# A change to a kernel

A Trainium2 kernel in raw Bass. Each change is traced through the code before it is run; then its result is given, and at the end why.

## The inputs

From the reference program:

~~~python
kernel_name = 'mk_flamingo_gated_d4_seqx_r8_5f686c'
~~~

The reference program's inputs, by name, type and shape:

~~~text
x: float32 [8, 128, 512]
ctx_4096: float32 [8, 128, 512]
mask_BxSxS2_bk0: bool [8, 128, 128]
g_xattn: float32 [4]
g_ffn: float32 [4]
L0_xattn_position_bias: float32 [32, 128, 128]
L0_xattn_ln_weight: float32 [512]
L0_xattn_w_q: float32 [4096, 512]
L0_xattn_w_k: float32 [4096, 512]
L0_xattn_w_v: float32 [4096, 512]
L0_xattn_w_out: float32 [512, 4096]
L0_ffn_W_base: float32 [512, 512]
L0_ffn_b_base: float32 [512]
L0_ffn_W_router: float32 [8, 512]
L0_ffn_A_stack: float32 [8, 16, 512]
L0_ffn_B_stack: float32 [8, 512, 16]
L1_xattn_Wq: float32 [1536, 512]
L1_xattn_Wk: float32 [384, 512]
L1_xattn_Wv: float32 [384, 512]
L1_xattn_Wo: float32 [512, 1536]
L1_ffn_W_base: float32 [512, 512]
L1_ffn_b_base: float32 [512]
L1_ffn_W_gate: float32 [8, 512]
L1_ffn_A: float32 [8, 16, 512]
L1_ffn_B: float32 [8, 512, 16]
L2_xattn_Wq: float32 [512, 512]
L2_xattn_bq: float32 [512]
L2_xattn_Wk: float32 [512, 512]
L2_xattn_bk: float32 [512]
L2_ffn_weight_q: int32 [512, 512]
L2_ffn_scale: float32 [512, 8]
L2_ffn_zp: float32 [512, 8]
L2_ffn_bias: float32 [512]
L3_xattn_Wq: float32 [512, 512]
L3_xattn_bq: float32 [512]
L3_xattn_Wk: float32 [512, 128]
L3_xattn_bk: float32 [128]
L3_xattn_Wv: float32 [512, 128]
L3_xattn_bv: float32 [128]
L3_xattn_Wo: float32 [512, 512]
L3_xattn_bo: float32 [512]
L3_ffn_w_gate: float32 [256, 512]
L3_ffn_s_wgate: float32 [256]
L3_ffn_w_up: float32 [256, 512]
L3_ffn_s_wup: float32 [256]
L3_ffn_w_down: float32 [512, 256]
L3_ffn_s_wdown: float32 [512]
L3_ffn_inv_gate: float32 [512]
L3_ffn_inv_up: float32 [512]
L3_ffn_inv_inter: float32 [256]
~~~

## The kernel

This version passes the check below. Parts that the changes do not touch are left out, as marked.

~~~python
from contextlib import ExitStack
import concourse.bass as bass
from concourse import mybir
F32 = mybir.dt.float32
F32R = mybir.dt.float32r
BF16 = mybir.dt.bfloat16
U8 = mybir.dt.uint8
U32 = mybir.dt.uint32
I32 = mybir.dt.int32
ALU = mybir.AluOpType
ACT = mybir.ActivationFunctionType
AX_X = mybir.AxisListType.X
P = 128
NB = 8
# ... lines 15 to 22 left out
NHP = H0 // 2
# ... lines 24 to 40 left out
UNITS = 12
PASSES = ((0, 0), (0, 1), (1, 0))
def build(nc, A, out):
    with ExitStack() as ctx:
        sems = {}
        def S(name):
            if name not in sems:
                sems[name] = ctx.enter_context(nc.semaphore(name))
            return sems[name]
# ... lines 50 to 264 left out
        def _(sp):
# ... lines 266 to 269 left out
            def load_bias(n, par):
                if not (isinstance(n, int) and n < 2):
                    sp.wait_ge(S("s_added"), 4 * (n - 1))
                sp.dma_start(pbias[:, par], A["pbias"][n].rearrange("h q k -> q h k")).then_inc(S(f"pb{par}_ld"), 16)
# ... lines 274 to 289 left out
            def step(n, par):
# ... lines 291 to 294 left out
                load_bias(n + 1, 1 - par)
            with sp.Fori(0, (NHP - 2) // 2) as it:
                step(2 * it + 1, 1)
                step(2 * it + 2, 0)
            load_w("v", NHP - 1)
            load_w("o", NHP - 1)
            sp.wait_ge(S("pj"), UNITS * (NHP - 1) + 4)
# ... lines 302 to 312 left out
            sp.wait_ge(S("pj"), UNITS * NHP)
# ... lines 314 to 368 left out
        def _(pool):
# ... lines 370 to 391 left out
            with pool.Fori(0, NHP - 2) as p:
                weights(p)
            split("v", NHP - 1)
            split("o", NHP - 2)
            split("o", NHP - 1)
# ... lines 397 to 471 left out
                    if u in (0, 2):
                        add_bias(L3X, i, tb["x3"], (u // 2,))
                    if u == 1 and not last:
                        rsqrt(NPAIR * (L3X - 1) + i + 1)
                    if u == 3 and not first:
                        f3_rsqrt(i - 1)
                    if u >= G3 and not first:
                        f3_smooth(i - 1, (u - G3) // 2, u % 2)
                    if u >= G3 and last:
                        c = u - G3
                        pool.wait_ge(S("wf_hi"), c + 2)
                        e = pool.tensor_tensor(wg3p[1][:, c, :], wg3[:, c, :], wg3p[0][:, c, :].bitcast(F32), ALU.subtract)
                        if c == DC - 1:
                            e.then_inc(S("wf_lo"), 1)
            x3_pool(0, True, False)
            with pool.Fori(1, NPAIR - 1) as i:
                x3_pool(i, False, False)
            x3_pool(NPAIR - 1, False, True)
            f3_rsqrt(NPAIR - 1)
            for j in range(2):
                for w in range(2):
                    f3_smooth(NPAIR - 1, j, w)
            def f3_add(i):
                for j in range(2):
                    pool.wait_ge(S("f3_yd"), 2 * i + j + 2)
                    pool.tensor_tensor(x_res[:, 2 * i + j, :], x_res[:, 2 * i + j, :], yd[:, j, :], ALU.add).then_inc(S("res"), 1)
            pairs(pool, f3_add)
        @block.scalar
        def _(act):
            def context_chunk(c):
                act.wait_ge(S(f"c{c}_loaded"), 16)
                act.activation(cT[0][:, c, :], c_raw[:, c, :], ACT.Copy).then_inc(S("c_hi"), 1)
            def round_w(m, n, used, count):
                act.wait_ge(S(f"w{m}_ld"), 16 * (n + 1))
                if used:
                    act.wait_ge(S(used), count)
                act.activation(w_part[m][0][:], w_stage[m][:], ACT.Copy).then_inc(S(f"w{m}_hi"), 1)
            def store_unit(p, par, u, order):
                act.wait_ge(S("pj"), UNITS * p + order + 1)
                src = bank(order if isinstance(p, int) and p == 0 and order < 4 else order % 2)
                if u < 8:
                    t = qT if u < 4 else kT
                    h, half = (u % 4) // 2, u % 2
                    act.activation(t[:, par, h, half * 512:(half + 1) * 512], src, ACT.Copy).then_inc(S("pj_out"), 1)
                else:
                    v = u - 8
                    act.activation(vA[:, par, 2 * v:2 * v + 2, :], src.rearrange("p (b n) -> p b n", b=2),
                                   ACT.Copy).then_inc(S("pj_out"), 1)
            round_w("k", 0, None, 0)
            for c in range(DC):
                context_chunk(c)
            round_w("v", 0, None, 0)
            act.wait_ge(S("c_lo"), DC)
            for u in range(4, 8):
                store_unit(0, 0, u, u - 4)
            round_w("q", 0, None, 0)
            for u in range(8, 12):
                for b in (2 * (u - 8), 2 * (u - 8) + 1):
                    act.wait_ge(S("xw_ready"), b + 1)
                    act.activation(xT[0][:, :, b * P:(b + 1) * P], xw[b % 4], ACT.Copy).then_inc(S("x_hi"), 1)
                store_unit(0, 0, u, u - 4)
            act.wait_ge(S("g_loaded"), 48)
            act.activation(gates[:], gates[:], ACT.Tanh).then_inc(S("gates_ready"), 1)
            round_w("k", 1, "pj", 4)
            act.wait_ge(S("xr_used"), NB)
            for u in range(3):
                store_unit(0, 0, u, u + 8)
            round_w("q", 1, "pj", 12)
            store_unit(0, 0, 3, 11)
            def exps(p, g):
                act.wait_ge(S("m_ready"), 4 * p + g + 1)
                for t in range(4):
                    e = act.activation(sA[:, g % 2, t, :], sA[:, g % 2, t, :], ACT.Exp, bias=nmA[:, g % 2, t:t + 1],
                                       scale=-1.0, accum_out=smA[:, g % 2, t:t + 1])
                e.then_inc(S("e_done"), 1)
            def store_pT(p, g):
                act.wait_ge(S("tp"), 4 * p + g + 1)
                act.activation(pTA[:, g % 2, :], bank(4), ACT.Copy).then_inc(S("pT_ready"), 1)
            def store_at(p, g):
# ... lines 551 to 566 stand in the diff
                store_at(p, 0)
                unit(3)
                store_pT(p, 1)
                unit(4)
# ... lines 571 to 578 stand in the diff
                unit(6)
                exps(p, 3)
                store_at(p, 2)
                unit(7)
                store_pT(p, 3)
                unit(8)
                store_at(p, 3)
                unit(9)
                if last_q:
# ... lines 588 to 598 stand in the diff
                    src, t = bank(j).rearrange("p (c t) -> p c t", c=DC), slice(j * P, (j + 1) * P)
                    if L in WHOLE:
                        act.activation(xnT[:, :, t], src, ACT.Copy).then_inc(S("xnT_ready"), 1)
                    if L in PARTS:
                        act.activation(xnTp[0][:, :, t], src, ACT.Copy).then_inc(S("xnT_hi"), 1)
            def high(part, raw, name):
                act.activation(part[:], raw, ACT.Copy).then_inc(S(name + "_hi"), 1)
            def context_high(n):
                act.wait_ge(S("cT_ld"), 16 * (n + 1))
                high(cTpp[0], cTp[:], "cT")
            def store_next(L, i, last):
                store_xnT(L + 1 if last else L, 0 if last else i + 1)
            def ffn_act(L):
                second = int(L == L1F)
                def body(i, last):
                    for j in range(2):
                        act.wait_ge(S("ffn_top"), NB * second + 2 * i + j + 1)
                        act.activation(e2[:, j, :], m8[:, j, 0:1], ACT.Exp, bias=m8[:, j, 1:2], scale=-1.0)\
                           .then_inc(S("ffn_e2"), 1)
                    for j in range(2):
                        act.wait_ge(S("ffn_hst"), NB * second + 2 * i + j + 1)
                        act.activation(hsT[:, j, :], bank(2 + j)[:, 256:256 + P], ACT.Copy).then_inc(S("ffn_hsT"), 1)
                    store_next(L, i, last)
                return body
            def x1_act(i, last):
                for c in range(NCH):
                    act.wait_ge(S("k1_mm"), NCH * i + c + 1)
                    src = bank(2 + c).rearrange("p (s b t) -> p b s t", s=2, b=2)
                    act.activation(k1[:, c].rearrange("p b (s t) -> p b s t", s=2), src[0:HD1], ACT.Copy)
                    act.activation(k1[c * BLK:(c + 1) * BLK, G1 - 1].rearrange("p b (s t) -> p b s t", s=2), src[HD1:P],
                                   ACT.Copy).then_inc(S("k1_ready"), 1)
                def queries(kv, c0, c1):
                    act.wait_ge(S("q1_mm"), 8 * i + 2 * kv + c0 // 2 + 1)
                    src = bank(6 + c0 // 2).rearrange("p (c t) -> p c t", c=2)
                    act.activation(q1[:, kv % 2, c0:c1, :], src[0:HD1, 0:c1 - c0], ACT.Copy, scale=float(HD1) ** -0.5)
                    for c in range(c0, c1):
                        e = act.activation(q1[c * BLK:(c + 1) * BLK, kv % 2, G1 - 1, :], src[HD1:P, c - c0], ACT.Copy,
                                           scale=float(HD1) ** -0.5)
                    e.then_inc(S("q1_ready"), 1)
                def probs(kv, b):
                    act.wait_ge(S("x1_max"), 8 * i + 2 * kv + b + 1)
                    s = banks2[1 + b][:].rearrange("p a (h k) -> p (a h) k", h=2)
                    for h in range(G1):
                        e = act.activation(p1[:, b, h, :], s[:, h, :], ACT.Exp, bias=nm[:, b, h:h + 1],
                                           accum_out=sm[:, b, h:h + 1])
                        if h % 2:
                            e.then_inc(S("x1_e"), 1)
                def probsT(kv, b):
                    for t in range(2):
                        act.wait_ge(S("x1_tp"), 2 * (8 * i + 2 * kv + b) + t + 1)
                        act.activation(pT1[:, t, :], bank(t), ACT.Copy).then_inc(S("x1_pT_hi"), 1)
                queries(0, 0, 2)
                queries(0, 2, NCH)
                def attended(kv, b):
                    act.wait_ge(S("x1_pv"), 8 * i + 2 * kv + b + 1)
                    src, t = bank(2 + 2 * b).rearrange("p (h t) -> p h t", h=G1), slice(b * P, (b + 1) * P)
                    act.activation(at1[0:HD1, NCH * kv:NCH * kv + NCH, t], src[0:HD1, 0:NCH], ACT.Copy)
                    if b == 1:
                        for c in range(NCH):
                            e = act.activation(at1[HD1:P, NCH * kv + c, t], src[c * BLK:(c + 1) * BLK, G1 - 1], ACT.Copy)
                        e.then_inc(S("x1_at1"), 1)
                for kv in range(KV1):
                    probs(kv, 0)
                    probs(kv, 1)
                    for b in range(2):
                        probsT(kv, b)
                        if kv + 1 < KV1:
                            queries(kv + 1, 2 * b, min(2 * b + 2, NCH))
                        attended(kv, b)
                if not last:
                    context_high(i + 1)
                store_next(L1X, i, last)
            def x2_queries(i):
                for c in range(DC):
                    if c % 2 == 0:
                        act.wait_ge(S("q2_mm"), 2 * i + c // 2 + 1)
                    e = act.activation(q2[:, c, :], bank(2 + c // 2)[:, (c % 2) * PT2:(c % 2 + 1) * PT2], ACT.Identity,
                                       bias=bq2[:, c:c + 1], scale=float(D) ** -0.5)
# ... lines 677 to 775 left out
        def _(pe):
            pe.sem_inc(S("o_done"), 1)
            pe.wait_ge(S("const_ready"), 1)
            def unit(p, par, u, order):
                if not (isinstance(p, int) and p == 0):
                    pe.wait_ge(S("pj_out"), UNITS * p + order - 1)
# ... lines 782 to 786 left out
                    h, half = (u % 4) // 2, u % 2
                    n = 0
                    for c in range(DC):
                        for l, r in PASSES:
                            mm = pe.matmul(dst, w[l][:, c, h * P:(h + 1) * P], t[r][:, c, half * 512:(half + 1) * 512],
                                           start=n == 0, stop=n == 3 * DC - 1)
                            n += 1
                else:
                    for k in range(2):
                        b, n = 2 * (u - 8) + k, 0
                        for c in range(DC):
                            for l, r in PASSES:
                                mm = pe.matmul(dst[:, k * PT2:(k + 1) * PT2], cT[l][:, c, b * P:(b + 1) * P],
                                               wv_["v"][r][:, c, :], start=n == 0, stop=n == 3 * DC - 1)
                                n += 1
                mm.then_inc(S("pj"), 1)
            pe.wait_ge(S("wk_lo"), 1)
            for c in range(DC):
                pe.wait_ge(S("c_lo"), c + 1)
                for u in range(4):
                    h, half = u // 2, u % 2
                    for n, (l, r) in enumerate(PASSES):
                        mm = pe.matmul(bank(u), wv_["k"][l][:, c, h * P:(h + 1) * P],
                                       cT[r][:, c, half * 512:(half + 1) * 512], start=c == 0 and n == 0,
                                       stop=c == DC - 1 and n == len(PASSES) - 1)
                    if c == DC - 1:
                        mm.then_inc(S("pj"), 1)
            for u in range(8, 12):
                for b in (2 * (u - 8), 2 * (u - 8) + 1):
                    pe.wait_ge(S("xr_ready"), b + 1)
                    if b >= 2:
                        pe.wait_ge(S("xw_ready"), b - 1)
                    for c in range(DC):
                        mm = pe.transpose(bank(4 + b % 2)[:, c * P:(c + 1) * P], xr[:, b, c * P:(c + 1) * P], ident[:])
                    mm.then_inc(S("xr_used"), 1)
                if u == 8:
                    pe.wait_ge(S("wv_lo"), 1)
                unit(0, 0, u, u - 4)
            pe.wait_ge(S("wq_lo"), 1)
            for u in range(4):
                pe.wait_ge(S("x_split"), NB // 2 * (u % 2 + 1))
                unit(0, 0, u, u + 8)
            def head_pair(p, par, hold=False, last=False):
                def proj_unit(u):
                    if u % 4 == 0:
                        pe.wait_ge(S(f"w{'qkv'[u // 4]}_lo"), p + 2)
                    unit(p + 1, 1 - par, u, u)
                def scores(g):
                    if g == 2:
                        pe.wait_ge(S("pj_out"), UNITS * (p + 1))
                    for t in range(4):
                        b = 4 * (g % 2) + t
                        mm = pe.matmul(bank(2 + g % 2)[:, t * P:(t + 1) * P], qT[:, par, g // 2, b * P:(b + 1) * P],
                                       kT[:, par, g // 2, b * P:(b + 1) * P], start=True, stop=True)
                    mm.then_inc(S("s_done"), 1)
                def turn(g):
                    pe.wait_ge(S("p_ready"), 4 * p + g + 1)
                    for t in range(4):
                        mm = pe.transpose(bank(4)[:, t * P:(t + 1) * P], sA[:, g % 2, t, :], ident[:])
                    mm.then_inc(S("tp"), 1)
                def attend(g):
                    pe.wait_ge(S("pT_ready"), 4 * p + g + 1)
                    pe.wait_ge(S("at_lo"), 4 * p + g + 1)
                    for t in range(4):
                        b = 4 * (g % 2) + t
                        mm = pe.matmul(bank(5)[:, t * P:(t + 1) * P], vA[:, par, b, (g // 2) * P:(g // 2 + 1) * P],
                                       pTA[:, g % 2, t * P:(t + 1) * P], start=True, stop=True)
                    mm.then_inc(S("pv"), 1)
                def out_products(p, b0, b1):
                    for b in range(b0, b1):
                        if isinstance(p, int) and p == NHP - 1 and b >= 2:
                            pe.wait_ge(S("res"), b - 1)
                        else:
                            pe.wait_ge(S("o_added"), NB * p + b + 1)
                        n = 0
                        for h in range(2):
                            for l, r in PASSES:
                                mm = pe.matmul(bank(6 + b % 2), atT[l][:, h, b * P:(b + 1) * P], wo_[r][:, h, :],
# ... lines 865 to 894 stand in the diff
                proj_unit(0)
                proj_unit(1)
                turn(0)
                proj_unit(2)
                attend(0)
                proj_unit(3)
                scores(2)
                turn(1)
                proj_unit(4)
                attend(1)
                proj_unit(5)
                scores(3)
                turn(2)
                proj_unit(6)
                attend(2)
                proj_unit(7)
                turn(3)
                proj_unit(8)
                attend(3)
# ... lines 914 to 920 stand in the diff
                head_pair(2 * it + 1, 1)
            head_pair(NHP - 2, 0, hold=True)
            head_pair(NHP - 1, 1, last=True)
            def turn_half(L, i, j):
                pe.wait_ge(S("xn_ready"), NB * (L - 1) + 2 * i + j + 1)
                for c in range(DC):
                    mm = pe.transpose(bank(j)[:, c * P:(c + 1) * P], xn[:, j, c * P:(c + 1) * P], ident[:])
                mm.then_inc(S("tr"), 1)
            def turn_xn(L, i):
                for j in range(2):
                    turn_half(L, i, j)
            def turn_next(L, i, last):
                turn_xn(L + 1 if last else L, 0 if last else i + 1)
            def wait_xnT(L, i, j):
                pe.wait_ge(S("xnT_ready"), NB * WHOLE[L] + 2 * i + j + 1)
            def wait_parts(L, i, j):
                pe.wait_ge(S("xnT_lo"), NB * PARTS[L] + 2 * i + j + 1)
            def split_product(dst, w, x, c0=0, c1=DC):
                for c in range(c0, c1):
                    for n, (l, r) in enumerate(PASSES):
                        mm = pe.matmul(dst, w(l, c), x(r, c), start=c == 0 and n == 0,
                                       stop=c == DC - 1 and n == len(PASSES) - 1)
                return mm
            def ffn_pe(L, f):
                w, second = ffn[f], int(L == L1F)
                def body(i, last):
                    for j in range(2):
                        wait_xnT(L, i, j)
                        for c in range(DC):
                            mm = pe.matmul(bank(2 + j)[:, 0:NE + P], xnT[:, c, j * P:(j + 1) * P], w["ra"][:, c, :],
                                           start=c == 0, stop=c == DC - 1)
                        mm.then_inc(S("ffn_ra"), 1)
                    for j in range(2):
                        pe.wait_ge(S("res"), NB * L + 2 * i + j - 1)
                        for c in range(DC):
                            pe.matmul(bank(4 + j), xnT[:, c, j * P:(j + 1) * P], w["base"][:, c, :],
                                      start=c == 0, stop=False)
                    for j in range(2):
                        pe.wait_ge(S("ffn_hs"), NB * second + 2 * i + j + 1)
                        pe.transpose(bank(2 + j)[:, 256:256 + P], hs[:, j, :], ident[:]).then_inc(S("ffn_hst"), 1)
                    turn_next(L, i, last)
                    for j in range(2):
                        pe.wait_ge(S("ffn_hsT"), NB * second + 2 * i + j + 1)
                        pe.matmul(bank(4 + j), hsT[:, j, :], w["up"][:], start=False, stop=True).then_inc(S("ffn_out"), 1)
                pe.wait_ge(S("ffn_ld"), 64 * (second + 1))
                pairs_ahead(pe, body)
            def x1_pe(i, last):
                wait_parts(L1X, i, 1)
                for s, t in ((1, xnTp), (0, cTpp)):
                    if s == 0:
                        pe.wait_ge(S("cT_lo"), i + 1)
                    for n in range(NCH):
                        if s == 1 and n == 2:
                            pe.wait_ge(S("res"), NB * L1X)
                        mm = split_product(bank(2 + n)[:, s * PT2:(s + 1) * PT2], lambda l, c: wk1[l][:, c, n * P:(n + 1) * P],
                                           lambda r, c: t[r][:, c, :])
                        if s == 0:
                            mm.then_inc(S("k1_mm"), 1)
                def queries(kv, k0, k1, c0=0, c1=DC):
                    for k in range(k0, k1):
                        n = (NCH * kv + k) * P
                        mm = split_product(bank(6 + k // 2)[:, (k % 2) * PT2:(k % 2 + 1) * PT2],
                                           lambda l, c: wq1[l][:, c, n:n + P], lambda r, c: xnTp[r][:, c, :], c0, c1)
                        if k > 0 and c1 == DC:
                            mm.then_inc(S("q1_mm"), 1)
                pe.wait_ge(S("res"), NB * L1X + 2 * i)
                pe.wait_ge(S("wq1_lo"), 1)
                queries(0, 0, NCH)
                for s, t in enumerate((cTpp, xnTp)):
                    for b in range(2):
                        if 2 * b + s < NCH:
                            pe.wait_ge(S("k1_lo"), NCH * i + 2 * b + s + 1)
                        mm = split_product(bank(2 + 2 * b + s)[:, 0:KV1 * HD1], lambda l, c: t[l][:, c, b * P:(b + 1) * P],
                                           lambda r, c: wv1[r][:, c, :])
                        mm.then_inc(S("v1_mm"), 1)
                def scores(kv, b):
                    q, k = (q1[:, kv % 2], q1_lo[:, kv % 2]), (k1[:, kv], k1_lo[kv])
                    for h in range(G1):
                        if h % 2 == 0 and b == 0:
                            pe.wait_ge(S("q1_lo"), 8 * i + 2 * kv + h // 2 + 1)
                        for n, (l, r) in enumerate(PASSES):
                            mm = pe.matmul(bank(2 + 2 * b + h // 2)[:, (h % 2) * PT2:(h % 2 + 1) * PT2],
                                           q[l][:, h, b * P:(b + 1) * P], k[r][:, b, :], start=n == 0,
                                           stop=n == len(PASSES) - 1)
                    mm.then_inc(S("x1_s"), 1)
                def turn(kv, b):
                    n = 8 * i + 2 * kv + b
                    pe.wait_ge(S("x1_p"), n + 1)
                    for s in range(2):
                        for h in range(G1):
                            mm = pe.transpose(bank(s)[:, h * P:(h + 1) * P], p1[:, b, h, s * P:(s + 1) * P], ident[:])
                        mm.then_inc(S("x1_tp"), 1)
# ... lines 1013 to 1030 left out
                for kv in range(KV1):
                    for b in range(2):
# ... lines 1033 to 1036 left out
                        scores(kv, b)
# ... lines 1038 to 1044 left out
                    for b in range(2):
                        turn(kv, b)
# ... lines 1047 to 1117 left out
            def x3_pe(i, first, last):
# ... lines 1119 to 1125 left out
                def scores(u):
                    j, g = u // G3, u % G3
                    for half in range(2):
                        pe.matmul(banks2[2 - u % 2][:, half, :], q3[:, g, j * P:(j + 1) * P],
                                  kbd[:, j, 4 * half:4 * half + 4, :], start=True, stop=True).then_inc(S("x3_s"), 1)
                def turn(u):
                    for half in range(2):
                        pe.wait_ge(S(f"x3_p{half}"), U3 * i + u + 1)
                        for h in range(4):
                            mm = pe.transpose(bank(half)[:, h * P:(h + 1) * P], p3[:, u % 3, 4 * half + h, :], ident[:])
                        mm.then_inc(S("x3_tp"), 1)
# ... lines 1137 to 1150 left out
                scores(0)
                pe.wait_ge(S("q3_ready"), 2 * i + 2)
                scores(1)
                if not first:
                    x3_project(i - 1, 1)
                for u in range(U3):
                    turn(u)
                    if u + 2 < U3:
                        scores(u + 2)
# ... lines 1160 to 1232 left out
        def _(dve):
            dve.sem_inc(S("at_lo"), 1)
# ... lines 1235 to 1254 left out
                                     op1=ALU.mult).then_inc(S("a_var"), 1)
            dve.wait_ge(S("a_rstd"), 1)
            for b in range(NB):
                dve.tensor_scalar(xr[:, b, :], x_res[:, b, :], mv[:, b, 0:1], rr[:, b:b + 1], ALU.subtract,
                                  ALU.mult).then_inc(S("xr_ready"), 1)
            dve.wait_ge(S("g_loaded"), 48)
            def x_lo(b):
                dve.wait_ge(S("x_hi"), b + 1)
                dve.tensor_tensor(xT[1][:, :, b * P:(b + 1) * P], xw[b % 4], xT[0][:, :, b * P:(b + 1) * P].bitcast(F32),
                                  ALU.subtract).then_inc(S("x_split"), 1)
            for b in range(NB):
                dve.wait_ge(S("xr_used"), b + 1)
                if b >= 4:
                    dve.wait_ge(S("x_split"), b - 3)
                dve.tensor_tensor(xw[b % 4], bank(4 + b % 2).rearrange("p (c t) -> p c t", c=DC),
                                  ln_w[:].unsqueeze(2).to_broadcast([P, DC, P]), ALU.mult).then_inc(S("xw_ready"), 1)
                if b >= 1:
                    x_lo(b - 1)
            x_lo(NB - 1)
            dve.wait_ge(S("m_loaded"), 16)
            dve.tensor_scalar(madd[:], mask_raw, -1.0, BIG, ALU.add, ALU.mult)
            dve.wait_ge(S("a_rstd"), 2)
            for b in range(NB):
                dve.tensor_scalar(x_res[:, b, :], x_res[:, b, :], mv[:, b, 0:1], rstd[:, b:b + 1], ALU.subtract, ALU.mult)
            dve.drain()
            dve.wait_ge(S("wq_hi"), 2)
            dve.tensor_tensor(w_part["q"][1][:], w_stage["q"][:], w_part["q"][0][:].bitcast(F32),
                              ALU.subtract).then_inc(S("wq_lo"), 1)
            def ln_stats(b0, k=0, done="var_ready", j0=0):
                for j in range(j0, 2):
                    dve.bn_stats(stat[:, k + j, :], x_res[:, b0 + j, :])
                dve.drain()
                for j in range(2):
                    dve.bn_aggr(mv[:, k + j, :], stat[:, k + j, :])
                dve.drain()
                dve.tensor_scalar(ve[:, k:k + 2], mv[:, k:k + 2, 1], EPS, None, ALU.add).then_inc(S(done), 1)
            def ln_apply(n, b0):
                dve.wait_ge(S("rstd_ready"), n + 1)
                if not (isinstance(n, int) and n == 0):
                    dve.wait_ge(S("tr"), 2 * n)
                for j in range(2):
                    dve.tensor_scalar(xn[:, j, :], x_res[:, b0 + j, :], mv[:, j, 0:1], rstd[:, j:j + 1],
                                      ALU.subtract, ALU.mult).then_inc(S("xn_ready"), 1)
            def head_pair(p, par, it, hold=False, last=False):
                def scores(g):
                    s, h, hb = sA[:, g % 2], g // 2, g % 2
                    if g == 0:
                        dve.wait_ge(S(f"pb{par}_ld"), 16 * (it + 1))
                    dve.wait_ge(S("s_done"), 4 * p + g + 1)
                    dve.tensor_tensor(s, bank(2 + g % 2).rearrange("p (t k) -> p t k", t=4),
                                      pbias[:, par, h, :].unsqueeze(1).to_broadcast([P, 4, P]), ALU.add)\
                       .then_inc(S("s_added"), 1)
                    dve.drain()
                    for t in range(4):
                        e = dve.tensor_tensor_reduce(out=s[:, t, :], in0=s[:, t, :], in1=madd[:, 4 * hb + t, :], scale=-1.0,
                                                     scalar=0.1 * BIG, op0=ALU.add, op1=ALU.min,
                                                     accum_out=nmA[:, g % 2, t:t + 1])
                    e.then_inc(S("m_ready"), 1)
                def norm(g):
                    dve.wait_ge(S("e_done"), 4 * p + g + 1)
                    dve.tensor_scalar(rsA[:, g % 2], smA[:, g % 2], SUM_FLOOR, None, ALU.max)
                    dve.drain()
                    dve.reciprocal(rsA[:, g % 2], rsA[:, g % 2])
                    dve.drain()
                    for t in range(4):
                        e = dve.tensor_scalar(sA[:, g % 2, t, :], sA[:, g % 2, t, :], rsA[:, g % 2, t:t + 1], None, ALU.mult)
                    e.then_inc(S("p_ready"), 1)
                def rest(g):
                    dve.wait_ge(S("at_hi"), 4 * p + g + 1)
                    at = slice((g % 2) * 512, (g % 2 + 1) * 512)
                    dve.tensor_tensor(atT[1][:, g // 2, at], bank(5), atT[0][:, g // 2, at].bitcast(F32), ALU.subtract)\
                       .then_inc(S("at_lo"), 1)
                def add_out(p, b):
                    dve.wait_ge(S("o_done"), NB * p + b + 2)
                    dve.tensor_tensor(x_res[:, b, :], bank(6 + b % 2), x_res[:, b, :], ALU.add).then_inc(S("o_added"), 1)
                if last:
                    scores(0)
                    scores(1)
# ... lines 1333 to 1351 stand in the diff
                    norm(0)
                    for g in range(1, 4):
                        scores(g)
                        norm(g)
                        rest(g - 1)
                if last:
                    def begin_sum(b):
                        dve.scalar_tensor_tensor(out=x_res[:, b, :], in0=x_res[:, b, :], scalar=gates[:, 0:1],
                                                 in1=x_raw[:, b, :], op0=ALU.mult, op1=ALU.add)
                    dve.wait_ge(S("x_again"), 32)
                    for b in range(NB // 2):
                        begin_sum(b)
                    rest(3)
                    for b in range(NB // 2, NB):
                        begin_sum(b)
                    dve.drain()
                    for b in range(NB):
                        dve.wait_ge(S("o_done"), NB * p + b + 2)
                        dve.scalar_tensor_tensor(out=x_res[:, b, :], in0=bank(6 + b % 2), scalar=gates[:, 0:1],
                                                 in1=x_res[:, b, :], op0=ALU.mult, op1=ALU.add).then_inc(S("res"), 1)
                        if b == 3:
                            ln_stats(0)
                        if b == 5:
                            ln_apply(0, 0)
                else:
                    rest(3)
                    if not hold:
                        for b in range(NB):
                            add_out(p, b)
            with dve.Fori(0, (NHP - 2) // 2) as it:
                head_pair(2 * it, 0, it)
                head_pair(2 * it + 1, 1, it)
            head_pair(NHP - 2, 0, (NHP - 2) // 2, hold=True)
            dve.wait_ge(S("gates_ready"), 1)
            dve.wait_ge(S("tb_ld"), 48)
            for k, g in (("f0", 4), ("f1", 5), ("f2", 6)):
                e = dve.tensor_scalar(tb[k][:], tb[k][:], gates[:, g:g + 1], None, ALU.mult)
            e.then_inc(S("tb_ready"), 1)
            head_pair(NHP - 1, 1, (NHP - 2) // 2, last=True)
            def next_stats(i):
                ln_stats(2 * i + 2 if not isinstance(i, int) else (2 * i + 2) % NB)
            def next_apply(L, i):
                ln_apply(NPAIR * (L - 1) + i + 1, 2 * i + 2 if not isinstance(i, int) else (2 * i + 2) % NB)
            def part_lo(L, i, j):
                if L in PARTS:
                    dve.wait_ge(S("xnT_hi"), NB * PARTS[L] + 2 * i + j + 1)
                    t = slice(j * P, (j + 1) * P)
                    dve.tensor_tensor(xnTp[1][:, :, t], bank(j).rearrange("p (c t) -> p c t", c=DC),
                                      xnTp[0][:, :, t].bitcast(F32), ALU.subtract).then_inc(S("xnT_lo"), 1)
            def next_lo(L, i, last):
                for j in range(2):
                    part_lo(L + 1 if last else L, 0 if last else i + 1, j)
            def update(i, j, src, gate, add):
                dve.scalar_tensor_tensor(out=x_res[:, 2 * i + j, :], in0=src, scalar=gates[:, gate:gate + 1], in1=add,
                                         op0=ALU.mult, op1=ALU.add).then_inc(S("res"), 1)
            def ffn_dve(L, gate, scaling):
                second = int(L == L1F)
                def body(i, last):
                    next_stats(i)
                    for j in range(2):
                        dve.wait_ge(S("ffn_ra"), NB * second + 2 * i + j + 1)
                        dve.tensor_copy(lg[:, j, :], bank(2 + j)[:, 0:NE])
                    dve.drain()
                    for j in range(2):
                        dve.max(m8[:, j, :], lg[:, j, :]).then_inc(S("ffn_top"), 1)
                    dve.drain()
                    for j in range(2):
                        dve.max_index(i8[:, j, :], m8[:, j, :], lg[:, j, :])
                    dve.drain()
                    dve.tensor_copy(idxf[:], i8[:, :, 0:2])
                    dve.wait_ge(S("ffn_e2"), NB * second + 2 * i + 2)
                    dve.tensor_scalar(tw[:, :, 2:3], e2[:], 1.0, None, ALU.add)
                    dve.drain()
                    dve.reciprocal(tw[:, :, 0:1], tw[:, :, 2:3])
                    dve.drain()
                    dve.tensor_tensor(tw[:, :, 1:2], tw[:, :, 0:1], e2[:], ALU.mult)
                    dve.drain()
                    for j in range(2):
# ... lines 1430 to 1454 left out
            def x1_dve(i, last):
# ... lines 1456 to 1487 left out
                def norm(kv, b):
                    for h in range(G1):
                        if h % 2 == 0:
                            dve.wait_ge(S("x1_e"), 2 * (8 * i + 2 * kv + b) + h // 2 + 1)
                            dve.reciprocal(rs[:, b, h:h + 2], sm[:, b, h:h + 2])
                            dve.drain()
                        e = dve.tensor_scalar(p1[:, b, h, :], p1[:, b, h, :], rs[:, b, h:h + 1], None, ALU.mult)
                    e.then_inc(S("x1_p"), 1)
# ... lines 1496 to 1506 left out
                for kv in range(KV1):
                    row_max(kv, 0)
                    row_max(kv, 1)
                    norm(kv, 0)
                    norm(kv, 1)
# ... lines 1512 to 1756 left out
def kernel(**inputs):
# ... lines 1758 to 1760 left out
    I = {k: np.asarray(v) for k, v in inputs.items()}
# ... lines 1762 to 1765 left out
    def heads(w):
        return w.reshape(NHP, 2 * P, DC, P).transpose(0, 3, 2, 1).reshape(NHP, P, DC * 2 * P)
# ... lines 1768 to 1774 left out
    arrays = {
# ... lines 1776 to 1778 left out
        "pbias": I["L0_xattn_position_bias"].reshape(NHP, 2, P, P), "ln_w": columns(I["L0_xattn_ln_weight"]),
        "w0q": heads(I["L0_xattn_w_q"]), "w0k": heads(I["L0_xattn_w_k"]), "w0v": heads(I["L0_xattn_w_v"]),
        "w0o": I["L0_xattn_w_out"].T.reshape(NHP, 2, P, D).transpose(0, 2, 1, 3).reshape(NHP, P, 2 * D),
# ... lines 1782 to 1809 left out
~~~

## The check

Each version is built for the chip and then run in the instruction-level simulator with its race detector on. The run must end, and the outputs must be finite and agree with the reference within bounds. A version can fail by a data race, a semaphore race, a deadlock, NaN or inf, wrong values, a read of memory that it has not written, or a refusal by the build. The simulator fills memory that was never written with NaN and refuses most reads of bytes that still belong to an earlier tile. The race detector takes semaphore waits and drains, with what follows from them, as order. Queue order serves between TensorE's matmuls and transposes, except in the row-tile case below; on another engine it does not order a compute instruction's write after an earlier compute instruction's read, whatever the distance. It also counts as data races, when nothing orders them, two engines on one PSUM bank and 32-partition quadrant, reads included; two matmuls from different row tiles of one tiling mode into one bank and quadrant; and two Pool instructions in which different Q7 cores both read or both write the same 16 partitions, the cores being counted from each operand's start partition. A wait on an engine's compute instruction covers its earlier compute instructions. Most reads of SBUF or PSUM bytes last written under another tensor's name are refused, padding included.

## Change 1, to the kernel above

~~~diff
--- before.py
+++ after.py
@@ -551,16 +551,14 @@
                 act.wait_ge(S("pv"), 4 * p + g + 1)
                 act.activation(atT[0][:, g // 2, (g % 2) * 512:(g % 2 + 1) * 512], bank(5), ACT.Copy)\
                    .then_inc(S("at_hi"), 1)
-            def head_pair(p, par, proj, last_q):
+            def head_pair(p, par, last_q):
                 def unit(u):
-                    if proj:
-                        store_unit(p + 1, 1 - par, u, u)
+                    store_unit(p + 1, 1 - par, u, u)
+                exps(p, 0)
                 unit(0)
-                exps(p, 0)
                 unit(1)
-                if proj:
-                    round_w("v", p + 1, "pj", UNITS * p + 12)
-                    round_w("o", p, "o_done", NB * p + 1)
+                round_w("v", p + 1, "pj", UNITS * p + 12)
+                round_w("o", p, "o_done", NB * p + 1)
                 store_pT(p, 0)
                 unit(2)
                 exps(p, 1)
@@ -571,8 +569,6 @@
                 exps(p, 2)
                 store_at(p, 1)
                 unit(5)
-                if not proj:
-                    round_w("o", p, "o_done", NB * p + 1)
                 if last_q:
                     round_w("q", p + 2, "pj", UNITS * (p + 1) + 4)
                 store_pT(p, 2)
@@ -588,11 +584,25 @@
                     round_w("k", p + 2, "pj", UNITS * (p + 1) + 8)
                 unit(10)
                 unit(11)
+            def last_pair(p):
+                exps(p, 0)
+                exps(p, 1)
+                store_pT(p, 0)
+                exps(p, 2)
+                store_at(p, 0)
+                store_pT(p, 1)
+                exps(p, 3)
+                store_at(p, 1)
+                store_pT(p, 2)
+                round_w("o", p, "o_done", NB * p + 1)
+                store_at(p, 2)
+                store_pT(p, 3)
+                store_at(p, 3)
             with act.Fori(0, (NHP - 2) // 2) as it:
-                head_pair(2 * it, 0, True, True)
-                head_pair(2 * it + 1, 1, True, True)
-            head_pair(NHP - 2, 0, True, False)
-            head_pair(NHP - 1, 1, False, False)
+                head_pair(2 * it, 0, True)
+                head_pair(2 * it + 1, 1, True)
+            head_pair(NHP - 2, 0, False)
+            last_pair(NHP - 1)
             def store_xnT(L, i):
                 for j in range(2):
                     act.wait_ge(S("tr"), NB * (L - 1) + 2 * i + j + 1)
@@ -865,30 +875,32 @@
                                                start=n == 0, stop=n == 5)
                                 n += 1
                         mm.then_inc(S("o_done"), 1)
-                def wait_out(p):
-                    pe.wait_ge(S("at_lo"), 4 * p + 5)
+                def wait_out(p, n):
+                    pe.wait_ge(S("at_lo"), 4 * p + (5 if n == NB else 4))
                     pe.wait_ge(S("wo_lo"), p + 1)
                 pe.wait_ge(S("pj_out"), UNITS * (p + 1) - 2)
                 if last:
                     scores(0)
                     scores(1)
-                    wait_out(p - 1)
+                    wait_out(p - 1, NB)
                     out_products(p - 1, 0, 3)
                     turn(0)
+                    scores(2)
                     out_products(p - 1, 3, 4)
                     attend(0)
-                    scores(2)
+                    turn(1)
                     out_products(p - 1, 4, 6)
-                    turn(1)
-                    out_products(p - 1, 6, 8)
+                    scores(3)
+                    out_products(p - 1, 6, NB)
                     attend(1)
-                    scores(3)
                     turn(2)
                     attend(2)
                     turn(3)
                     attend(3)
-                    wait_out(p)
-                    out_products(p, 0, NB)
+                    wait_out(p, NB // 2)
+                    out_products(p, 0, NB // 2)
+                    wait_out(p, NB)
+                    out_products(p, NB // 2, NB)
                     return
                 scores(0)
                 scores(1)
@@ -914,7 +926,7 @@
                 for u in range(9, 12):
                     proj_unit(u)
                 if not hold:
-                    wait_out(p)
+                    wait_out(p, NB)
                     out_products(p, 0, NB)
             with pe.Fori(0, (NHP - 2) // 2) as it:
                 head_pair(2 * it, 0)
@@ -1333,19 +1345,19 @@
                     add_out(p - 1, 0)
                     norm(0)
                     add_out(p - 1, 1)
+                    norm(1)
                     add_out(p - 1, 2)
-                    norm(1)
+                    scores(2)
                     add_out(p - 1, 3)
-                    scores(2)
                     rest(0)
                     add_out(p - 1, 4)
+                    norm(2)
                     add_out(p - 1, 5)
-                    norm(2)
+                    scores(3)
                     add_out(p - 1, 6)
                     add_out(p - 1, 7)
-                    scores(3)
+                    norm(3)
                     rest(1)
-                    norm(3)
                     rest(2)
                 else:
                     scores(0)
~~~

### Trace

1. The hunks in order.
- ACT `head_pair`: drops `proj`, puts `exps(p, 0)` ahead of `unit(0)`, and makes the "v" and "o" rounding unconditional. It touches sA, smA, banks 0/1, `m_ready`, `e_done`, `pj_out`.
- ACT: removes the late `if not proj` round.
- ACT: adds `last_pair`, with all four `exps`, `store_pT`, `store_at` and one `round_w("o")`. It touches sA, pTA, atT[0], banks 4 and 5.
- PE: `wait_out(p, n)` now waits for at_lo 4p+5 or 4p+4. The last pair reorders `scores(2)`, `turn(1)`, `scores(3)` and splits the final out_products into halves (banks 2 to 7).
- PE: the ordinary call becomes `wait_out(p, NB)`.
- - DVE last pair: `norm` and `scores` move around the `add_out`s and `rest`s.

2. ACT loop pair: can `exps(p, 0)` before `unit(0)` block? It needs m_ready 4p+1, from DVE `scores(0)`, which needs s_done 4p+1. PE issues `scores(0)` after `pe.wait_ge(S("pj_out"), UNITS * (p + 1) - 2)`. For p=0 that is 10, and ACT stored all 12 units in its preamble. For p=1 it is 22, stored during pair 0. DVE reaches `scores(0)` after the previous pair's `add_out`s, whose products PE queues before this pair's scores. Those need wo_lo p, whose `round_w("o", p-1)` ACT did one pair earlier. Nothing here needs unit 0 of this pair, so no cycle arises. The hidden `weights` loop on Pool is not judged; the round order k/v/o/q on ACT is unchanged.

3. Hazards of that move. exps(p,0) writes smA[0], last read in norm(p-1,2), which precedes the DVE `scores(0)` that increments m_ready. `unit(0)` writes qT[1-par] after waiting pj 12(p+1)+1, a PE matmul that follows pair p-1's score reads. Bank 0 is read only after that same wait, and PE's later unit waits on pj_out. These are covered.

4. The removed `proj` branches: the only remaining callers are `head_pair(2 * it, 0, True)`, `(2 * it + 1, 1, True)` and `head_pair(NHP - 2, 0, False)`, all of which had `proj` True. `last_pair` keeps the "o" round, with the same o_done NB*p+1 wait.

5. Deadlock in the last pair, p = NHP-1. The o_done offset is 1 (`pe.sem_inc(S("o_done"), 1)`) and at_lo has 1 from DVE. o_added's starting value is left out. An offset of 2 is what the passing waits `NB * p + b + 1` imply, since block 0 could never start otherwise; block b then waits for add_out(b-2), the last user of its bank.
- PE: scores 0, 1; at_lo 4p+1 comes from DVE rest(p-1,3). Products 0, 1, 2 run; 2 needs add_out(0), which DVE does right after scores 0, 1.
- turn(0) needs norm(0), next on DVE; ACT has done exps(0). scores(2) has no unmet wait, as ACT stored all units in the previous pair. Product 3 needs add_out(1), next on DVE.
- attend(0) needs store_pT(0); ACT does exps(1) first, whose m_ready is already given. turn(1) needs norm(1), which follows add_out(1).
- Products 4 and 5 need add_out(2) and (3). DVE: add 2, scores(2) (s_done 4p+3 given), add 3. These do not wait on ACT.
- DVE rest(0) needs store_at(0), after exps(2) on ACT; m_ready 4p+3 came from scores(2), and pv from attend(0).
- PE scores(3) is free. Product 6 needs add 4, after rest(0). Product 7 needs add 5, after norm(2), whose e_done came from exps(2).

6. Continuing: DVE scores(3) has s_done 4p+4; adds 6 and 7 follow products 6 and 7. attend(1) needs store_pT(1), directly after store_at(0) on ACT, and at_lo 4p+2 from rest(0). ACT exps(3) has m_ready from scores(3), so norm(3) proceeds. store_at(1) then rest(1) follow attend(1). turn(2) has norm(2); store_pT(2); attend(2) needs at_lo 4p+3, rest(1). `round_w("o", p, "o_done", NB*p+1)` needs 1+8p increments, reached at product 7. store_at(2), rest(2), then attend(3) at at_lo 4p+4. store_pT(3) follows turn(3), which has norm(3). Every wait is fed.

7. Does moving `scores(2)` before `attend(0)` overwrite something? It writes bank 2, last read by DVE scores(0). The preceding `turn(0)` waited p_ready 4p+1, from norm(0), after both scores(0) and scores(1). That covers bank 3 for scores(3) as well.

8. Is sA[0] overwritten before turn(0) reads it? DVE scores(2) waits s_done 4p+3, incremented by a PE matmul after turn(0). The Trainium skill's TensorE page says matmuls complete in program order, and a wait covers earlier ones. scores(3) and sA[1]: turn(1) precedes PE scores(3). Both hold.

9. nmA, smA, rsA. scores(2) rewrites nmA[0]; exps(0) read it, and norm(0) waited e_done 4p+1 beforehand. exps(2) rewrites smA[0] after m_ready 4p+3, later than norm(0). norm(2) rewrites rsA[0] after norm(0)'s reads; norm(1)'s `dve.drain()` lies between. norm(3) and rsA[1]: drains in scores(2), norm(2) and scores(3) lie between.

10. Banks 4 and 5, pTA. turn(1) writes bank 4 after attend(0), which waited store_pT(0). store_pT(2) rewrites pTA[0] after tp 4p+3, behind attend(0). attend(g) waits at_lo, so rest(g-1) and store_at(g-1) are out of bank 5.

11. atT is the riskiest buffer, since pair p-1's products still read it. store_at(0) writes columns 0:512, used by products 0 to 3; it waits pv 4p+1 from `attend(0)`, which still follows `out_products(p - 1, 3, 4)`. store_at(1) writes 512:1024 after attend(1), after `out_products(p - 1, 6, NB)`. No overlap remains.

12. Is at_lo 4p+4 enough for products 0 to 3 of the last pair? They read both heads, columns 0:512: g=0 (head 0) and g=2 (head 1). 4p+4 = 1 + 4p + 3, so rest(0), (1), (2) are done, and rest(2) followed at_hi of store_at(2). The pending store_at(3) and rest(3) write head 1, columns 512:1024: disjoint. The second wait at 4p+5 brings in rest(3) for blocks 4 to 7.

13. Early products against the final sum: blocks 0 and 1 wait o_added 8p+1 and 8p+2, freeing banks 6 and 7. Block 2 waits res 1, which DVE gives after rest(3); that needs attend(3), already issued before. PE stalling at block 2 holds up nothing DVE needs. wo_lo p+1 depends on ACT's round, which needs no product of pair p.

14. begin_sum reads x_res just written by add_out. Formerly scores(3) and norm(3) drained after add 7; now norm(3) still follows add 7 with two drains. That closes the read-after-write.

15. Weighing: no cycle, unordered access or changed arithmetic appears. The riskiest new access is the early read of atT columns 0:512 while group 3 is unfinished; `pe.wait_ge(S("at_lo"), 4 * p + (5 if n == NB else 4))` closes it. The forecast is that the version passes, with residual doubt in the left-out SP and Pool lines.

Verdict before the run: it passes the check (chance of passing: 92 in 100).

### Result

The version passed the check.

## Why change 1 passed

A near version failed with a data race:

~~~text
RaceCondition: Single-core race (core 0)
WRITE(atT0) without proper synchronization with prior op READ(atT0) which is PE instruction #4566, but this WRITE is only synchronized with PE instructions through #4564.
Prior Instruction I-3572 :  PE Matmult out=[dt.float32@banks3_set:[[1024, 128], [1, 512]]] in=[dt.float32r@w_o1_set:[[1024, 128], [1, 512]], dt.float32r@atT0_set+768:[[2048, 128], [1, 128]]] start_tensor_calc=False stop_tensor_calc=False tile_size=(128, 128) tile_position=(0, 0) 
[cut]
~~~

From that version to this one:

~~~diff
--- before.py
+++ after.py
@@ -592,9 +592,9 @@
                 store_at(p, 0)
                 store_pT(p, 1)
+                exps(p, 3)
                 store_at(p, 1)
                 store_pT(p, 2)
-                exps(p, 3)
+                round_w("o", p, "o_done", NB * p + 1)
                 store_at(p, 2)
-                round_w("o", p, "o_done", NB * p + 1)
                 store_pT(p, 3)
                 store_at(p, 3)
@@ -892,8 +892,7 @@
                     out_products(p - 1, 4, 6)
                     scores(3)
+                    out_products(p - 1, 6, NB)
                     attend(1)
-                    out_products(p - 1, 6, 7)
                     turn(2)
-                    out_products(p - 1, 7, NB)
                     attend(2)
                     turn(3)
@@ -1356,8 +1355,8 @@
                     add_out(p - 1, 5)
                     scores(3)
+                    add_out(p - 1, 6)
+                    add_out(p - 1, 7)
+                    norm(3)
                     rest(1)
-                    add_out(p - 1, 6)
-                    norm(3)
-                    add_out(p - 1, 7)
                     rest(2)
                 else:
~~~

The tightest place is atT in the last pair. Products of pair p-1 for blocks 4 to 7 read `atT[l][:, h, b * P:(b + 1) * P]`, columns 512 to 1024, while ACT's `store_at(1)` overwrites those columns of `atT[0]` for head 0. Its only wait printed beside the write is `act.wait_ge(S("pv"), 4 * p + g + 1)`, which the last matmul of `attend(1)` satisfies. The order therefore rests on TensorE position: `out_products(p - 1, 6, NB)` stands before `attend(1)`, so the wait covers those reads.

In the near version blocks 6 and 7 came after `attend(1)`. Its message fits: the read at `atT0_set+768` into `banks3_set` with `w_o1_set` is block 6 (6 * 128 = 768, bank 6), head 0, second of `PASSES`. The write is covered only through #4564, likely the end of `attend(1)`; the read is #4566. The writer is likely `store_at(1)`, as the message prints only `WRITE(atT0)`.

The rule comes from the check's text: a wait on an engine's compute instruction covers its earlier compute instructions; nothing there extends it to later ones. The message shows it applied. The other halves close too: `store_at(0)` follows products 0 to 3, and `wait_out(p, NB // 2)` asks at_lo 4p+4, which is rest(0) to rest(2).

The trace in hindsight. The forecast was right. Step 11 decided it: `store_at(1)` comes after attend(1), "after `out_products(p - 1, 6, NB)`", exactly the order the near version lacked. Recounting at_lo (4p+1, 4p+4, 4p+5), o_done 8p+1 and pj_out 10 and 22 confirms the rest. One reason is false: step 5 says that without an offset of 2 block 0 could never start, but `NB * p + b + 1` is 1 for block 0 of pair 0, so an offset of 1 would start it. The offset of 2 is needed by block 1 of the last pair, which waits for 8p+2 when `add_out` gives only 8p, so the conclusion of step 5 stands. Step 15 names the early read of columns 0:512 as riskiest; the near run broke instead at columns 768 onward, a place step 11 had already closed. Step 5 took the o_added offset of 2 by inference, its first value being left out, and the SP and Pool lines were not visible. The pass settles both doubts for this simulator; a chip run is not run.

To carry over. When TensorE work is reordered around a matmul whose semaphore releases another engine's overwrite, list every TensorE read of the old contents of the overwritten columns and check that it is issued before that incrementing matmul, or that the overwrite also waits, directly or through another engine's wait and increment, for a later TensorE increment that covers it.
